# A change to a kernel

A Trainium2 kernel in raw Bass. Each change is traced through the code before it is run; then its result is given, and at the end why.

## The inputs

From the reference program:

~~~python
kernel_name = 'mk_metaformer_d1_conv_nchw256_r4_f9a9d7'
~~~

The reference program's inputs, by name, type and shape:

~~~text
x: float32 [8, 64, 32, 32]
L0_conv_w_in: float32 [16, 64]
L0_conv_w_out: float32 [64, 16]
L0_conv_bin_weights: float32 [16, 8, 3]
L0_ffn_gate_w: float32 [64, 16]
L0_ffn_gate_b: float32 [16]
L0_ffn_w1: float32 [16, 64, 128]
L0_ffn_w2: float32 [16, 64, 128]
L0_ffn_w3: float32 [16, 128, 64]
~~~

## The kernel

This version passes the check below. Parts that the changes do not touch are left out, as marked.

~~~python
from contextlib import ExitStack
import numpy as np
import concourse.bass as bass
from concourse import mybir
F32 = mybir.dt.float32
F16 = mybir.dt.float16
BF16 = mybir.dt.bfloat16
ALU = mybir.AluOpType
ACT = mybir.ActivationFunctionType
AX_X = mybir.AxisListType.X
B, C, H, W = 8, 64, 32, 32
M = 16
N_ANGLES, RADIUS_WIDTH, OVERLAP = 8, 8, 1.5
N_RADII = max(H // 2, W // 2) // RADIUS_WIDTH + 1
AR = N_ANGLES * N_RADII
E, HID = 16, 128
P = 128
G = B // 2
PIX = H * W
COLS = G * PIX
BLK = 512
NBLK = COLS // BLK
QUADS, KT, QPIX = 4, 2, PIX // 4
CHUNKS = 16
TOK = COLS * 2 // CHUNKS
SUB = TOK // P
# ... lines 27 to 40 stand in the diff
def first_chunk(c):
    return isinstance(c, int) and c == 0
def wait_past(eng, semaphore, value):
    if not isinstance(value, int) or value > 0:
        eng.wait_ge(semaphore, value)
def over_chunks(eng, chunk):
    chunk(0)
    with eng.Fori(1, CHUNKS) as c:
# ... lines 49 to 53 left out
def hartley_tables():
    xy = np.arange(QPIX)
# ... lines 56 to 68 left out
def bin_table():
# ... lines 70 to 73 left out
    theta = (np.arctan2(y, x) + f(np.pi)) % f(np.pi)
    ridx = np.clip(np.floor(r / f(RADIUS_WIDTH)).astype(np.int32), 0, N_RADII - 1)
    delta = np.pi / N_ANGLES
    half = OVERLAP * delta / 2.0
    centers = (np.arange(N_ANGLES, dtype=f) * f(delta) + f(delta / 2.0))[:, None, None]
    dist = np.abs(theta[None] - centers)
    w = np.clip(f(1.0) - dist / f(half), f(0.0), None) * (dist < f(half))
    w = w / (w.sum(axis=0, keepdims=True) + f(1e-8))
    full = w[:, None] * (ridx[None, None] == np.arange(N_RADII)[None, :, None, None])
    full = np.fft.ifftshift(full.astype(np.float64), axes=(-2, -1))
    flip = np.roll(full[:, :, ::-1, ::-1], 1, axis=(-2, -1))
    sym = (full + flip) / 2
    a = np.arange(QPIX)
    cols = [sym[:, :, 2 * (a // 16) + cls // 2, 2 * (a % 16) + cls % 2] for cls in range(4)]
    return np.ascontiguousarray(np.stack(cols, 2).reshape(AR, PIX).astype(f))
# ... lines 89 to 102 stand in the diff
        def sb(name, shape, dt=F32):
# ... lines 104 to 112 stand in the diff
        eps_conv, eps_ffn = sb("eps_conv", [P, 1]), sb("eps_ffn", [P, 1])
        w_in_bd = sb("w_in_bd", [P, 2 * M])
        w_out_bd = sb("w_out_bd", [P, 2 * M])
        w_out_all = sb("w_out_all", [P, P])
        w_outs = sb("w_outs", [P, 2, P])
        cw = sb("cw", [P, TOKW])
        bw_rows = sb("bw_rows", [AR, M])
        bw_cols = sb("bw_cols", [AR, B, M])
        shared = sb("shared", [P, 8, PIX])
        fwd, neg, inv = (shared[:, 2 * n:2 * n + 2, :].rearrange("p k (c n) -> p k c n", c=4) for n in range(3))
# ... lines 123 to 139 stand in the diff
        ct = sb("ct", [P, PTILES, TOKW])
        ssq1, std1, rstd1, rstd1_1 = (sb(n, [P, TILES]) for n in ("ssq1", "std1", "rstd1", "rstd1_1"))
        half_b = sb("half_b", [P, BLK])
        fold1 = sb("fold1", [P, 2, 2, QPIX])
# ... lines 144 to 146 left out
        proj = pw[:, :, :].rearrange("p a (u r) -> p (a u) r", r=2 * M)
        pwc = sb("pwc", [P, 2, BLK])
        mag = sb("mag", [P, 2, BLK])
        rmag, unit, unit1, zed = (scratch[:, k, :, :] for k in range(4))
        filt = sb("filt", [P, 4, QPIX])
# ... lines 152 to 167 stand in the diff
        hid_hi, hid_lo = (t[:, :, :].rearrange("p a n -> p (a n)").bitcast(F16).rearrange("p (k n) -> p k n", k=SLOTS)
                          for t in (filt, enh))
        ffn_hi, ffn_lo = sb("ffn_hi", [P, TOK], F16), sb("ffn_lo", [P, TOK], F16)
        res = sb("res", [P, 2 * P])
        bank = [ctx.enter_context(nc.psum_tensor(f"bank{i}", [P, BLK], F32)) for i in range(6)]
        sums = ctx.enter_context(nc.psum_tensor("sums", [P, 2, BLK], F32))
        bank += [sums[:, k, :] for k in range(2)]
        def sum_bank(c):
            return bank[6 + c % 2] if isinstance(c, int) else sums[:, bass.ds(c % 2, 1), :].rearrange("p o n -> p (o n)")
        in_win, in_wout, in_bw, in_cst, in_gate = (sem(n) for n in ("in_win", "in_wout", "in_bw", "in_cst", "in_gate"))
        in_x = [sem(f"in_x{n}") for n in range(NBLK)]
        in_fwd, in_neg, in_inv, in_bins = sem("in_fwd"), sem("in_neg"), sem("in_inv"), sem("in_bins")
        in_w1, in_w2, in_w3 = sem("in_w1"), sem("in_w2"), sem("in_w3")
# ... lines 181 to 200 stand in the diff
                             "hidlo_done"))
        down_done, ffnhi_done, ffn_done, fin_done, res_done, stored = (
            sem(n) for n in ("down_done", "ffnhi_done", "ffn_done", "fin_done", "res_done", "stored"))
        x_v = x.rearrange("(g h) c a b -> (h c) g (a b)", h=2)
# ... lines 205 to 216 stand in the diff
            sp.dma_start(fwd, t_fwd.rearrange("p (k c n) -> p k c n", k=KT, c=4)).then_inc(in_fwd, 16)
            sp.dma_start(neg, t_neg.rearrange("p (k c n) -> p k c n", k=KT, c=4)).then_inc(in_neg, 16)
            sp.dma_start(bins, t_bins).then_inc(in_bins, 16)
            for n, (w, raw) in enumerate(((w1, w1_raw), (w2, w2_raw))):
# ... lines 221 to 227 stand in the diff
            sp.wait_ge(wsplit, 1)
            sp.dma_start(sel_raw, t_sel.rearrange("p (e n) -> p e n", e=E)).then_inc(in_sel, 16)
            def store(c):
                sp.wait_ge(res_done, c + 2)
                g, q = c // (PIX // (2 * P)), c % (PIX // (2 * P))
                dst = out_v[:, bass.ds(g, 1), bass.ds(q * (2 * P), 2 * P)].rearrange("p o n -> p (o n)")
                sp.dma_start(dst, res[:, :]).then_inc(stored, 16)
            with sp.Fori(0, CHUNKS) as c:
                store(c)
            sp.wait_ge(stored, 16 * CHUNKS)
        @block.scalar
        def _(act):
            act.wait_ge(zeroed, 1)
            for h in range(2):
                act.dma_start(w_in_bd[h * C:(h + 1) * C, h * M:(h + 1) * M], w_in).then_inc(in_win, 16)
            for h in range(2):
                act.dma_start(w_out_bd[h * C:(h + 1) * C, h * M:(h + 1) * M], w_out).then_inc(in_wout, 16)
            act.dma_start(bw_rows[:, :], bin_w).then_inc(in_bw, 16)
            def squares(n):
                if n >= 2:
                    act.wait_ge(ssq1_done, n - 1)
                for k in range(2):
                    act.wait_ge(ct_ps, 2 * n + k + 1)
                    nc.scalar.activation(cen_sq[:, n % 2, k * 2 * P:(k + 1) * 2 * P].rearrange("p (u n) -> p u n", u=2),
                                         bank[(2 * n + k) % 6][:, 0:2 * TOKW].rearrange("p (u n) -> p u n", u=2)[:, :, 0:P],
                                         ACT.Square).then_inc(sq_done, 1)
            for n in range(NBLK):
                act.wait_ge(in_x[n], 16)
                for k in range(KT):
                    last = nc.scalar.copy(xq[:, (2 * n + k) * 2 * P:(2 * n + k + 1) * 2 * P].rearrange("p (q x y) -> p q x y", q=2, y=16),
                                          x_img[:, n, k, :, :, :])
# ... lines 259 to 265 stand in the diff
            act.wait_ge(eps_set, 2)
            act.wait_ge(ssq1_done, NBLK)
# ... lines 268 to 283 stand in the diff
                act.wait_ge(tok_done, n + 1)
                if n >= 2:
                    act.wait_ge(xp_ps, n - 1)
                nc.scalar.copy(parts[:, n % 2, :, 0, :], tok[:, n % 2, :, :]).then_inc(hi_done, 1)
            def transposed_out(n):
                act.wait_ge(xp_ps, n + 1)
                nc.scalar.copy(xp[:, 2 * n:2 * n + 2, :].rearrange("p c n -> p (c n)"),
                               bank[4 + n % 2][:, :].bitcast(F16)).then_inc(xp_done, 1)
            for n in range(NBLK + 3):
                if n < NBLK:
                    act.wait_ge(cen_done, n + 1)
                    if n >= 2:
                        act.wait_ge(ssq_done, n - 1)
                    nc.scalar.activation(cen_sq[:, n % 2, :].rearrange("p (u n) -> p u n", u=4), ct[:, 4 * n:4 * n + 4, 0:P],
                                         ACT.Square).then_inc(censq_done, 1)
                if 1 <= n <= NBLK:
                    cols = slice(BT * (n - 1), BT * n)
                    act.wait_ge(ssq_done, n)
                    nc.scalar.activation(std_t[:, cols], ssq[:, cols], ACT.Sqrt, bias=eps_ffn[:, :], scale=1.0 / C).then_inc(stdt_done, 1)
                if 2 <= n < NBLK + 2:
                    high(n - 2)
                if n >= 3:
                    transposed_out(n - 3)
# ... lines 307 to 314 stand in the diff
                wait_past(act, down_done, n - SLOTS + 1)
                nc.scalar.copy(hid_hi[:, e % SLOTS, :], hid[:, e % SLOTS, :]).then_inc(hidhi_done, 1)
            def chunk_sum(c):
                act.wait_ge(down_done, E * (c + 1))
                wait_past(act, fin_done, c)
                nc.scalar.activation(ffn_hi[:, :], sum_bank(c), ACT.Copy, scale=1.0 / (WSCALE * HSCALE)).then_inc(ffnhi_done, 1)
            def chunk(c):
                for e in range(E):
# ... lines 323 to 325 left out
                    nc.scalar.activation(gated[:, e % 2, :], bank[e % 2][:, :], ACT.Silu, scale=1.0 / WSCALE).then_inc(silu_done, 1)
# ... lines 327 to 331 left out
            for e in range(E - LO_LAG, E):
                high_part(CHUNKS - 1, e)
            chunk_sum(CHUNKS - 1)
        @block.tensor
        def _(pe):
            pe.wait_ge(in_cst, 16)
            pe.wait_ge(in_win, 16 * 2)
            nc.tensor.matmul(bank[7][:, 0:2 * M], centre, w_in_bd[:, :], start=True, stop=True).then_inc(w_ps, 1)
# ... lines 340 to 345 stand in the diff
                if m >= 6:
                    pe.wait_ge(ct_done, m - 5)
                for k in range(2):
                    col = (2 * m + k) * P
                    last = nc.tensor.matmul(bank[m % 6][:, k * TOKW:(k + 1) * TOKW], xq[:, col:col + P], cw[:, :], start=True, stop=True)
                last.then_inc(ct_ps, 1)
            pe.wait_ge(bw_set, 1)
            pe.wait_ge(in_bins, 16)
            pe.wait_ge(w_set, 2)
            for k in range(2):
                last = nc.tensor.matmul(bank[6 + k][:, :], bw_cols[:, :, :].rearrange("a b m -> a (b m)"),
                                        bins[:, k * BLK:(k + 1) * BLK], start=True, stop=True)
            last.then_inc(gain_done, 1)
# ... lines 359 to 361 left out
            for cls in range(4):
                for table, first_bank in ((fwd, 0), (neg, 2)):
                    dst = bank[first_bank + cls // 2][:, (cls % 2) * QPIX:(cls % 2 + 1) * QPIX]
                    for kt in range(KT):
                        last = nc.tensor.matmul(dst, fold2[:, cls, kt * P:(kt + 1) * P], table[:, kt, cls, :],
                                                start=(kt == 0), stop=(kt == KT - 1))
                if cls % 2:
                    last.then_inc(dft_done, 1)
            for cls in range(4):
                if cls % 2 == 0:
                    pe.wait_ge(filt_done, cls // 2 + 1)
                for kt in range(KT):
                    col = ((cls % 2) * KT + kt) * P
                    last = nc.tensor.transpose(bank[4 + cls // 2][:, col:col + P], filt[:, cls, kt * P:(kt + 1) * P], ident)
                if cls % 2:
                    last.then_inc(filt_tp, 1)
            pe.wait_ge(in_inv, 16)
            for cls in range(4):
                if cls % 2 == 0:
                    pe.wait_ge(filt_to, cls // 2 + 1)
                for kt in range(KT):
                    last = nc.tensor.matmul(bank[cls // 2][:, (cls % 2) * QPIX:(cls % 2 + 1) * QPIX], filt_t[:, cls, kt, :],
                                            inv[:, kt, cls, :], start=(kt == 0), stop=(kt == KT - 1))
                if cls % 2:
                    last.then_inc(inv_done, 1)
            pe.wait_ge(enh_done, 1)
# ... lines 388 to 399 stand in the diff
                if n >= 2:
                    pe.wait_ge(xp_done, n - 1)
                for s in range(BT):
                    last = nc.tensor.transpose(bank[4 + n % 2][:, :].bitcast(F16)[:, s * P:(s + 1) * P],
                                               parts[:, n % 2, s, :, :].rearrange("p a c -> p (a c)"), ident16[:, :])
                last.then_inc(xp_ps, 1)
            def logits(n):
                pe.wait_ge(xp_done, n + 1)
                for t in range(BT * n, BT * (n + 1)):
                    c, s = t // SUB, t % SUB
                    dst = bank[6 + t * E // BLK][:, t * E % BLK:t * E % BLK + E]
                    lhs = xp[:, c, s * P:(s + 1) * P]
# ... lines 412 to 454 stand in the diff
                if e == 0:
                    wait_past(pe, res_done, c)
                lhs = w3_parts[:, e, :, :].rearrange("p a c -> p (a c)")
                nc.tensor.matmul(sum_bank(c), lhs, hid_hi[:, e % SLOTS, :], start=(e == 0), stop=False)
                pe.wait_ge(hidlo_done, n + 1)
                if step is not None:
                    wait_past(pe, hid_done, step - 1)
                nc.tensor.matmul(sum_bank(c), lhs, hid_lo[:, e % SLOTS, :], start=False, stop=(e == E - 1)).then_inc(down_done, 1)
            def merge_parts(c):
                pe.wait_ge(ffn_done, c + 1)
                for h in range(2):
                    for part in (ffn_hi, ffn_lo):
                        cols = part[:, :].rearrange("p (j h n) -> p j h n", h=2, n=P)[:, :, h, :]
                        last = nc.tensor.matmul(sum_bank(c)[:, 0:2 * P], merge16[:, h, :], cols,
                                                start=(h == 0 and part is ffn_hi), stop=(h == 1 and part is ffn_lo))
                last.then_inc(fin_done, 1)
            def chunk(c):
                tokens = xp[:, bass.ds(c, 1), :].rearrange("p o n -> p (o n)")
                weights = dt[:, bass.ds(c, 1), :].rearrange("p o n -> p (o n)")
                for e in range(E):
# ... lines 475 to 477 left out
                    nc.tensor.matmul(bank[e % 2][:, :], w1_lo[:, e, :], tokens, start=False, stop=True).then_inc(h1_done, 1)
                    wait_past(pe, both_done, n - 1)
                    nc.tensor.matmul(bank[2 + e % 2][:, :], w2_hi[:, e, :], tokens, start=True, stop=False)
                    nc.tensor.matmul(bank[2 + e % 2][:, :], w2_lo[:, e, :], tokens, start=False, stop=True).then_inc(h2_done, 1)
                    if ce := before(c, e, DOWN_LAG):
                        down(*ce, step=n)
                    else:
                        wait_past(pe, hid_done, n - 1)
                    nc.tensor.matmul(bank[4 + e % 2][:, :], sel[:, e, :], weights, start=True, stop=True).then_inc(bcast_done, 1)
# ... lines 487 to 489 left out
            for e in range(E - DOWN_LAG, E):
                down(CHUNKS - 1, e)
            merge_parts(CHUNKS - 1)
        @block.vector
        def _(dve):
            own = [0]
            def step(ins):
                own[0] += 1
                ins.then_inc(dve_own, 1)
                dve.wait_ge(dve_own, own[0])
            nc.vector.memset(w_in_bd[:, :], 0.0)
            nc.vector.memset(w_out_bd[:, :], 0.0).then_inc(zeroed, 1)
            nc.vector.memset(eps_conv[:, :], EPS_CONV_LN).then_inc(eps_set, 1)
# ... lines 503 to 508 stand in the diff
            dve.wait_ge(in_bw, 16)
            nc.vector.tensor_copy(bw_cols[:, :, :], bw_rows[:, :].unsqueeze(1).to_broadcast([AR, B, M])).then_inc(bw_set, 1)
            dve.wait_ge(in_wout, 16 * 2)
            nc.vector.tensor_copy(w_out_all[:, :].rearrange("p (g m) -> p g m", g=G),
                                  w_out_bd[:, :].unsqueeze(1).to_broadcast([P, G, 2 * M])).then_inc(wide_set, 1)
            for m in range(PTILES // 2):
                dve.wait_ge(sq_done, m + 1)
                nc.vector.tensor_copy(ct[:, 2 * m:2 * m + 2, :].rearrange("p u n -> p (u n)"), bank[m % 6][:, 0:2 * TOKW]).then_inc(ct_done, 1)
                if m % 2:
                    n = m // 2
                    nc.vector.tensor_reduce(ssq1[:, BT * n:BT * (n + 1)], cen_sq[:, n % 2, :].rearrange("p (t c) -> p t c", c=C),
                                            AX_X, ALU.add).then_inc(ssq1_done, 1)
# ... lines 521 to 527 stand in the diff
                nc.vector.tensor_tensor(pairs[:, :, 0, :], fold1[:, :, 0, :], fold1[:, :, 1, :], ALU.add)
                return nc.vector.tensor_tensor(pairs[:, :, 1, :], fold1[:, :, 0, :], fold1[:, :, 1, :], ALU.subtract)
            quads = proj.rearrange("p (g a k b) r -> p a b g k r", g=G, a=2, b=2)
            for sign, op in enumerate((ALU.add, ALU.subtract)):
                for qy in range(2):
                    last = nc.vector.tensor_tensor(fold1[:, sign, qy, :].rearrange("p (k g r) -> p g k r", k=KT, g=G),
# ... lines 534 to 552 stand in the diff
            nc.vector.tensor_tensor(fold1[:, 0, :, :], even, odd, ALU.add)
            step(nc.vector.tensor_tensor(fold1[:, 1, :, :], even, odd, ALU.subtract))
            over_columns(enh[:, :, :]).then_inc(enh_done, 1)
            for n in range(NBLK + 2):
                if n < NBLK:
# ... lines 558 to 564 stand in the diff
                                            AX_X, ALU.add).then_inc(ssq_done, 1)
                if n >= 2:
                    b = n - 2
                    dve.wait_ge(stdt_done, b + 1)
                    nc.vector.reciprocal(rstd_t[:, BT * b:BT * (b + 1)], std_t[:, BT * b:BT * (b + 1)]).then_inc(rstdt_done, 1)
                    dve.wait_ge(rstdt_done, b + 1)
                    if b >= 2:
                        dve.wait_ge(lo_done, b - 1)
                    nc.vector.tensor_tensor(tok[:, b % 2, :, :].rearrange("p (u h) c -> p u h c", h=2), ct_cen[:, 4 * b:4 * b + 4, :, :],
# ... lines 574 to 613 stand in the diff
                dve.wait_ge(both_done, n + 1)
                wait_past(dve, hidlo_done, n - SLOTS + 1)
                nc.vector.tensor_tensor(hid[:, e % SLOTS, :], bank[4 + e % 2][:, :], both[e % SLOTS], ALU.mult).then_inc(hid_done, 1)
            def sum_low_part(c):
                dve.wait_ge(ffnhi_done, c + 1)
                nc.vector.scalar_tensor_tensor(ffn_lo[:, :], sum_bank(c), 1.0 / (WSCALE * HSCALE), ffn_hi[:, :],
                                               ALU.mult, ALU.subtract).then_inc(ffn_done, 1)
            def result(c):
# ... lines 622 to 625 left out
                nc.vector.tensor_tensor(res[:, :].rearrange("p (x q y) -> p q x y", q=2, y=16), quads, x1, ALU.add).then_inc(res_done, 1)
            def chunk(c):
                for e in range(E):
# ... lines 629 to 634 left out
                    nc.vector.tensor_tensor(both[e % SLOTS], bank[2 + e % 2][:, :], gated[:, e % 2, :], ALU.mult).then_inc(both_done, 1)
# ... lines 636 to 640 left out
            weigh(CHUNKS - 1, E - 1)
            sum_low_part(CHUNKS - 1)
            result(CHUNKS - 1)
        @block.gpsimd
        def _(pool):
            pool.wait_ge(rstd1_done, 1)
            nc.gpsimd.tensor_scalar(rstd1_1[:, :], rstd1[:, :], 1.0, None, ALU.add).then_inc(rstd1_1_done, 1)
            pool.wait_ge(rstd1_1_done, 1)
            for n in range(NBLK):
                nc.gpsimd.tensor_tensor(ct_cen[:, 4 * n:4 * n + 4, :, :], ct_cen[:, 4 * n:4 * n + 4, :, :],
                                        per_tile(rstd1_1[:, BT * n:BT * (n + 1)], C), ALU.mult).then_inc(base_done, 1)
            pool.wait_ge(in_gate, 16 * 3)
            nc.gpsimd.tensor_scalar(gate_raw[:, :], gate_raw[:, :], WSCALE, None, ALU.mult).then_inc(pool_own, 1)
            pool.wait_ge(pool_own, 1)
# ... lines 655 to 677 stand in the diff
                wait_past(pool, down_done, n - SLOTS + 1)
                nc.gpsimd.tensor_tensor(hid_lo[:, e % SLOTS, :], hid[:, e % SLOTS, :], hid_hi[:, e % SLOTS, :],
                                        ALU.subtract).then_inc(hidlo_done, 1)
# ... lines 681 to 686 left out
def kernel(**inputs):
# ... lines 688 to 691 left out
    tables = {"t_const": constant_tile(), "t_fwd": fwd, "t_neg": neg, "t_inv": inv, "t_bins": bin_table(), "t_sel": selector_table()}
# ... lines 693 to 706 left out
~~~

## The check

Each version is built for the chip and then run in the instruction-level simulator with its race detector on. The run must end, and the outputs must be finite and agree with the reference within bounds. A version can fail by a data race, a semaphore race, a deadlock, NaN or inf, wrong values, a read of memory that it has not written, or a refusal by the build. The simulator fills memory that was never written with NaN and refuses most reads of bytes that still belong to an earlier tile.

## Change 1, to the kernel above

~~~diff
--- before.py
+++ after.py
@@ -27,14 +27,16 @@
 TILES = CHUNKS * SUB
 BT = TILES // NBLK
 PTILES = TILES // 2
-TOKW = P + 2 * M
+TOKW = P + 2 * M + 2
 EPS_CONV_LN, EPS_FFN_LN, EPS_MAG = 1e-6, 1e-5, 1e-8
 SQRT_MIN = 2.0 ** -116
 WSCALE = 64.0
 HSCALE = 8.0
 FAR = 1e30
+EXP_AT = 3
 X1_BANKS = (0, 1, 6, 7)
 DPARTS = 3
+DROWS = DPARTS * 2 * E
 LO_LAG, DOWN_LAG = 1, 4
 SLOTS = 4
 FIN_AT = DOWN_LAG + 3
@@ -89,14 +91,14 @@
 def constant_tile():
     eye = np.eye(P)
     mean = np.kron(np.eye(2), np.full((C, C), 1.0 / C))
-    rev = np.broadcast_to(E - np.arange(E), (P, E))
+    rev = np.broadcast_to((E - np.arange(E))[None, :, None], (P, E, TILES)).reshape(P, -1)
     merge = np.zeros((2, C, 2, 2, C))
     for h in range(2):
         merge[:, np.arange(C), h, h, np.arange(C)] = 1
-    return np.ascontiguousarray(np.concatenate([eye, eye - mean, mean, rev, merge.reshape(P, 2 * P)], 1).astype(np.float32))
+    return np.ascontiguousarray(np.concatenate([eye, eye - mean, mean, merge.reshape(P, 2 * P), rev], 1).astype(np.float32))
 def selector_table():
-    sel = np.tile(np.eye(E), (DPARTS, 1))[:, :, None]
-    return np.ascontiguousarray(np.broadcast_to(sel, (DPARTS * E, E, P)).reshape(DPARTS * E, -1).astype(np.float32))
+    sel = np.tile(np.eye(E), (DPARTS * 2, 1))[:, :, None]
+    return np.ascontiguousarray(np.broadcast_to(sel, (DROWS, E, P)).reshape(DROWS, -1).astype(np.float32))
 def build(nc, x, w_in, w_out, bin_w, gate_w, gate_b, w1, w2, w3, t_const, t_fwd, t_neg, t_inv, t_bins, t_sel, out):
     ctx = ExitStack()
     with ctx:
@@ -104,9 +106,11 @@
             return ctx.enter_context(nc.sbuf_tensor(name, shape, dt))
         def sem(name):
             return ctx.enter_context(nc.semaphore(name))
-        cst = sb("cst", [P, 5 * P + E])
-        ident, centre, mean64, rev_iota = cst[:, 0:P], cst[:, P:2 * P], cst[:, 2 * P:3 * P], cst[:, 3 * P:3 * P + E]
-        merge = cst[:, 3 * P + E:5 * P + E].rearrange("p (h m) -> p h m", h=2)
+        cst = sb("cst", [P, 5 * P])
+        ident, centre, mean64 = cst[:, 0:P], cst[:, P:2 * P], cst[:, 2 * P:3 * P]
+        merge = cst[:, 3 * P:5 * P].rearrange("p (h m) -> p h m", h=2)
+        rev_raw = sb("rev_raw", [P, E * TILES])
+        rev_iota = sb("rev_iota", [P, E, TILES], BF16)
         ident16 = sb("ident16", [P, P], F16)
         merge16 = sb("merge16", [P, 2, P], F16)
         identb = sb("identb", [P, P], BF16)
@@ -123,17 +127,19 @@
         bins = shared[0:AR, 6, :]
         filt_t = shared[:, 7, :].rearrange("p (c k n) -> p c k n", c=4, k=KT)
         xp = shared[:, 0:4, :].rearrange("p a n -> p (a n)").bitcast(F16).rearrange("p (c n) -> p c n", c=CHUNKS)
-        dt = shared[0:DPARTS * E, 4:8, :].rearrange("p a n -> p (a n)").bitcast(BF16).rearrange("p (c n) -> p c n", c=CHUNKS)
+        dt = shared[0:DROWS, 4:8, :].rearrange("p a n -> p (a n)").bitcast(BF16).rearrange("p (c n) -> p c n", c=CHUNKS)
         gate_raw = sb("gate_raw", [P, E])
         gate_hi, gate_lo = sb("gate_hi", [P, E], F16), sb("gate_lo", [P, E], F16)
         gate_b_all = sb("gate_b_all", [P, E])
-        w1_raw, w2_raw = sb("w1_raw", [P, E, HID]), sb("w2_raw", [P, E, HID])
+        w1_raw = sb("w1_raw", [P, E, HID])
+        w23_raw = sb("w23_raw", [P, E * (HID + C)])
+        w2_raw = w23_raw[:, 0:E * HID].rearrange("p (e n) -> p e n", e=E)
+        w3_raw = w23_raw[:, E * HID:].rearrange("p (e n) -> p e n", e=E)
         w1_hi, w2_hi = sb("w1_hi", [P, E, HID], F16), sb("w2_hi", [P, E, HID], F16)
         w1_lo, w2_lo = sb("w1_lo", [P, E, HID], F16), sb("w2_lo", [P, E, HID], F16)
-        w3_raw = sb("w3_raw", [P, E, C])
         w3_parts = sb("w3_parts", [P, E, 2, C], F16)
-        sel_raw = w1_raw[0:DPARTS * E, :, :]
-        sel = sb("sel", [DPARTS * E, E, P], BF16)
+        sel_raw = w1_raw[0:DROWS, :, :]
+        sel = sb("sel", [DROWS, E, P], BF16)
         xs = sb("xs", [P, COLS])
         scratch = sb("scratch", [P, 4, 2, BLK])
         xq = scratch[:, :, :, :].rearrange("p a b n -> p (a b n)")
@@ -152,16 +158,19 @@
         enh = sb("enh", [P, 4, QPIX])
         cen_sq = sb("cen_sq", [P, 2, BLK])
         ssq = sb("ssq", [P, TILES])
+        mean1 = sb("mean1", [P, TILES])
         std_t, rstd_t = sb("std_t", [P, TILES]), sb("rstd_t", [P, TILES])
         tok = sb("tok", [P, 2, BT, C])
         parts = sb("parts", [P, 2, BT, 2, C], F16)
-        lg, lg2, cand, first, second = (t.rearrange("p k (t e) -> p (k t) e", e=E)
-                                        for t in (mag[:, :, :], rmag, unit, unit1, zed))
-        m1, m2, top = sb("m1", [P, TILES]), sb("m2", [P, TILES]), sb("top", [P, TILES])
-        gap, ratio, wt1, wt2 = (sb(n, [P, TILES]) for n in ("gap", "ratio", "wt1", "wt2"))
-        rest = second
-        disp = sb("disp", [P, TILES, E])
-        disp_parts = sb("disp_parts", [P, TILES, DPARTS, E], BF16)
+        lg, lg2 = (t.rearrange("p k (e t) -> p (k e) t", t=TILES) for t in (mag[:, :, :], rmag))
+        cand = sb("cand", [P, E, TILES], BF16)
+        chosen = sb("chosen", [P, 2, E, TILES], BF16)
+        m1, m2 = sb("m1", [P, TILES]), sb("m2", [P, TILES])
+        top = sb("top", [P, TILES], BF16)
+        gap, ratio, total = (sb(n, [P, TILES]) for n in ("gap", "ratio", "total"))
+        wt = sb("wt", [P, 2, TILES])
+        wt_parts = sb("wt_parts", [P, DPARTS, 2, TILES], BF16)
+        disp_parts = w23_raw[:, :].bitcast(BF16).rearrange("p (a k e t) -> p a k e t", a=DPARTS, k=2, e=E)
         gated = fold1[:, :, :, :].rearrange("p a b n -> p a (b n)")
         both = [t[:, k, :] for t in (pw, pwc) for k in range(2)]
         hid = power[:, :, :, :].rearrange("p a b n -> p (a b) n")
@@ -181,20 +190,20 @@
         zeroed, eps_set = sem("zeroed"), sem("eps_set")
         dve_own, pool_own = sem("dve_own"), sem("pool_own")
         id16_set, bw_set = sem("id16_set"), sem("bw_set")
-        wsplit = sem("wsplit")
+        wraw_done, whi_done, wsplit = sem("wraw_done"), sem("whi_done"), sem("wsplit")
         gate_set = sem("gate_set")
-        in_cw, wide_set, w_ps, w_set = (sem(n) for n in ("in_cw", "wide_set", "w_ps", "w_set"))
+        in_rev, in_cw, means_set, wide_set, w_ps, w_set = (sem(n) for n in ("in_rev", "in_cw", "means_set", "wide_set", "w_ps", "w_set"))
         xq_done, ct_ps, sq_done, ct_done, ssq1_done, std1_done, rstd1_done, rstd1_1_done, base_done = (
             sem(n) for n in ("xq_done", "ct_ps", "sq_done", "ct_done", "ssq1_done", "std1_done", "rstd1_done",
                              "rstd1_1_done", "base_done"))
         fold_done, dft_done, gain_done = (sem(n) for n in ("fold_done", "dft_done", "gain_done"))
-        pow_a, pow_sum, mag_done, filt_done, filt_tp, filt_to, inv_done = (
-            sem(n) for n in ("pow_a", "pow_sum", "mag_done", "filt_done", "filt_tp", "filt_to", "inv_done"))
-        odd_out, enh_done, x1_ps, x1_done = (sem(n) for n in ("odd_out", "enh_done", "x1_ps", "x1_done"))
+        pow_a, pow_sum, ln_done, mag_done, filt_done, filt_tp, filt_to, inv_done = (
+            sem(n) for n in ("pow_a", "pow_sum", "ln_done", "mag_done", "filt_done", "filt_tp", "filt_to", "inv_done"))
+        odd_out, enh_done, mean1_done, x1t_done, x1_ps, x1_done = (sem(n) for n in ("odd_out", "enh_done", "mean1_done", "x1t_done", "x1_ps", "x1_done"))
         cen_ps, cen_done, censq_done, ssq_done, stdt_done, rstdt_done = (
             sem(n) for n in ("cen_ps", "cen_done", "censq_done", "ssq_done", "stdt_done", "rstdt_done"))
         tok_done, hi_done, lo_done, xp_ps, xp_done = (sem(n) for n in ("tok_done", "hi_done", "lo_done", "xp_ps", "xp_done"))
-        in_sel, sel_set, dt_ps, dt_done = (sem(n) for n in ("in_sel", "sel_set", "dt_ps", "dt_done"))
+        in_sel, sel_set, dt_ps, dt_even, dt_odd = (sem(n) for n in ("in_sel", "sel_set", "dt_ps", "dt_even", "dt_odd"))
         lg_done, lg_out, gap_done, ratio_done, disp_done = (sem(n) for n in ("lg_done", "lg_out", "gap_done", "ratio_done", "disp_done"))
         h1_done, h2_done, bcast_done, silu_done, both_done, hid_done, hidhi_done, hidlo_done = (
             sem(n) for n in ("h1_done", "h2_done", "bcast_done", "silu_done", "both_done", "hid_done", "hidhi_done",
@@ -205,12 +214,16 @@
         out_v = out.rearrange("(g h) c a b -> (h c) g (a b)", h=2)
         x_img = xs[:, :].rearrange("p (n k x q y) -> p n k q x y", n=NBLK, k=KT, q=2, y=16)
         ct_cen = ct[:, :, 0:P].rearrange("p u (h c) -> p u h c", h=2)
+        weight_parts = ((w1_raw[:, :, :], w1_hi[:, :, :], w1_lo[:, :, :]), (w2_raw, w2_hi[:, :, :], w2_lo[:, :, :]),
+                        (w3_raw, w3_parts[:, :, 0, :], w3_parts[:, :, 1, :]))
+        def mean_cols(t):
+            return t.rearrange("p (h c) -> p h c", h=2)[:, :, 0]
         def per_tile(t, width):
             return t.rearrange("p (u h) -> p u h", h=2).unsqueeze(3).to_broadcast([P, t.shape[-1] // 2, 2, width])
         block = ctx.enter_context(nc.Block())
         @block.sync
         def _(sp):
-            sp.dma_start(cst[:, :], t_const).then_inc(in_cst, 16)
+            sp.dma_start(cst[:, :], t_const[:, 0:5 * P]).then_inc(in_cst, 16)
             sp.dma_start(cw[:, 0:P], t_const[:, P:2 * P]).then_inc(in_cw, 16)
             for n in range(NBLK):
                 sp.dma_start(xs[:, n * BLK:(n + 1) * BLK], x_v[:, n // 2, (n % 2) * BLK:(n % 2 + 1) * BLK]).then_inc(in_x[n], 16)
@@ -221,7 +234,8 @@
                 for h in range(2):
                     sp.dma_start(raw[h * C:(h + 1) * C, :, :], w).then_inc((in_w1, in_w2)[n], 16)
             sp.dma_start(inv, t_inv.rearrange("p (k c n) -> p k c n", k=KT, c=4)).then_inc(in_inv, 16)
-            sp.dma_start(w3_raw[:, :, :], w3).then_inc(in_w3, 16)
+            sp.dma_start(w3_raw, w3).then_inc(in_w3, 16)
+            sp.dma_start(rev_raw[:, :], t_const[:, 5 * P:]).then_inc(in_rev, 16)
             for h in range(2):
                 sp.dma_start(gate_raw[h * C:(h + 1) * C, :], gate_w).then_inc(in_gate, 16)
             sp.dma_start(gate_b_all[:, :], gate_b.rearrange("(o e) -> o e", o=1).to_broadcast([P, E])).then_inc(in_gate, 16)
@@ -259,7 +273,7 @@
                 last.then_inc(xq_done, 1)
                 if n == 0:
                     act.wait_ge(w_ps, 1)
-                    nc.scalar.copy(cw[:, P:TOKW], bank[7][:, 0:2 * M]).then_inc(w_set, 1)
+                    nc.scalar.copy(cw[:, P:P + 2 * M], bank[7][:, 0:2 * M]).then_inc(w_set, 1)
                 else:
                     squares(n - 1)
             squares(NBLK - 1)
@@ -268,16 +282,29 @@
             nc.scalar.activation(std1[:, :], ssq1[:, :], ACT.Sqrt, bias=eps_conv[:, :], scale=1.0 / C).then_inc(std1_done, 1)
             act.wait_ge(w_ps, 2)
             nc.scalar.copy(w_outs[:, :, :], bank[6][:, 0:2 * P].rearrange("p (a n) -> p a n", a=2)).then_inc(w_set, 1)
+            def high_weights(n):
+                raw, hi, _ = weight_parts[n]
+                act.wait_ge((in_w1, in_w2, in_w3)[n], (32, 32, 16)[n])
+                nc.scalar.activation(raw, raw, ACT.Copy, scale=WSCALE).then_inc(wraw_done, 1)
+                act.wait_ge(wraw_done, n + 1)
+                nc.scalar.copy(hi, raw).then_inc(whi_done, 1)
+            high_weights(0)
             for k in range(2):
                 act.wait_ge(dft_done, k + 1)
                 nc.scalar.activation(power[:, k, 0, :], bank[k][:, :], ACT.Square)
                 nc.scalar.activation(power[:, k, 1, :], bank[2 + k][:, :], ACT.Square).then_inc(pow_a, 1)
-            for k in range(2):
                 act.wait_ge(pow_sum, k + 1)
-                nc.scalar.activation(mag[:, k, :], pwc[:, k, :], ACT.Sqrt, scale=0.5).then_inc(mag_done, 1)
+                nc.scalar.activation(mag[:, k, :], pwc[:, k, :], ACT.Ln, scale=0.5).then_inc(ln_done, 1)
+                act.wait_ge(ln_done, k + 1)
+                nc.scalar.activation(rmag[:, k, :], mag[:, k, :], ACT.Exp, scale=-0.5).then_inc(mag_done, 1)
+            high_weights(1)
+            high_weights(2)
             for k in range(2):
                 act.wait_ge(filt_tp, k + 1)
                 nc.scalar.copy(filt_t[:, 2 * k:2 * k + 2, :, :], bank[4 + k][:, :].rearrange("p (c k n) -> p c k n", c=2, k=KT)).then_inc(filt_to, 1)
+                if k == 0:
+                    act.wait_ge(in_sel, 16)
+                    nc.scalar.copy(sel[:, :, :], sel_raw).then_inc(sel_set, 1)
             act.wait_ge(inv_done, 2)
             nc.scalar.copy(half_b[:, :], bank[1][:, :]).then_inc(odd_out, 1)
             def high(n):
@@ -307,8 +334,13 @@
             for n in range(NBLK):
                 act.wait_ge(x1_ps, n + 1)
                 nc.scalar.copy(xs[:, n * BLK:(n + 1) * BLK], bank[X1_BANKS[n % 4]][:, :]).then_inc(x1_done, 1)
-            act.wait_ge(gap_done, 1)
-            nc.scalar.activation(ratio[:, :], gap[:, :], ACT.Exp).then_inc(ratio_done, 1)
+                if n == EXP_AT:
+                    act.wait_ge(gap_done, 1)
+                    nc.scalar.activation(ratio[:, :], gap[:, :], ACT.Exp).then_inc(ratio_done, 1)
+            for n in range(1, CHUNKS // 2, 2):
+                act.wait_ge(dt_ps, n + 1)
+                nc.scalar.copy(dt[:, 2 * n:2 * n + 2, :].rearrange("p c n -> p (c n)"),
+                               bank[3][0:DROWS, :].bitcast(BF16)).then_inc(dt_odd, 1)
             def high_part(c, e):
                 n = E * c + e
                 act.wait_ge(hid_done, n + 1)
@@ -340,6 +372,7 @@
             pe.wait_ge(wide_set, 1)
             nc.tensor.matmul(bank[6][:, 0:2 * P], w_out_all[:, :], cst[:, P:3 * P], start=True, stop=True).then_inc(w_ps, 1)
             pe.wait_ge(in_cw, 16)
+            pe.wait_ge(means_set, 1)
             pe.wait_ge(w_set, 1)
             for m in range(PTILES // 2):
                 pe.wait_ge(xq_done, m // 2 + 1)
@@ -388,12 +421,14 @@
             def project_back(n):
                 g, qx = n // 2, n % 2
                 rows = slice(2 * M * g, 2 * M * (g + 1))
-                if n >= 4:
-                    pe.wait_ge(cen_done, n - 3)
+                if n >= 3:
+                    pe.wait_ge(cen_done, n - 2)
                 for u in range(4):
                     kt, qy = u // 2, u % 2
-                    last = nc.tensor.matmul(bank[n % 4][:, u * P:(u + 1) * P], enh[rows, 2 * qx + qy, kt * P:(kt + 1) * P],
-                                            w_outs[rows, 0, :], start=True, stop=True)
+                    lhs = enh[rows, 2 * qx + qy, kt * P:(kt + 1) * P]
+                    nc.tensor.matmul(bank[n % 3][:, u * P:(u + 1) * P], lhs, w_outs[rows, 0, :], start=True, stop=True)
+                    last = nc.tensor.matmul(bank[3][:, (4 * n + u) * 2:(4 * n + u + 1) * 2], lhs, mean_cols(w_outs[rows, 1, :]),
+                                            start=True, stop=True)
                 last.then_inc(cen_ps, 1)
             def transpose_parts(n):
                 pe.wait_ge(lo_done, n + 1)
@@ -412,43 +447,38 @@
                     nc.tensor.matmul(dst, lhs, gate_hi[:, :], start=True, stop=False)
                     last = nc.tensor.matmul(dst, lhs, gate_lo[:, :], start=False, stop=True)
                 last.then_inc(lg_done, 1)
-            for n in range(4):
+            for n in range(3):
                 project_back(n)
             pe.wait_ge(id16_set, 1)
             pe.wait_ge(gate_set, 1)
             for n in range(NBLK):
-                if n + 4 < NBLK:
-                    project_back(n + 4)
+                if n + 3 < NBLK:
+                    project_back(n + 3)
                 transpose_parts(n)
                 if n >= 1:
                     logits(n - 1)
             logits(NBLK - 1)
             for n in range(NBLK):
-                g, qx = n // 2, n % 2
-                rows = slice(2 * M * g, 2 * M * (g + 1))
-                dst = bank[X1_BANKS[n % 4]]
+                pe.wait_ge(x1t_done, n + 1)
                 if n == 2:
                     pe.wait_ge(lg_out, 1)
                 if n >= 4:
                     pe.wait_ge(x1_done, n - 3)
-                nc.tensor.matmul(dst[:, :], w_outs[rows, 1, :],
-                                 enh[rows, 2 * qx:2 * qx + 2, :].rearrange("p q (k n) -> p k q n", k=KT), start=True, stop=False)
-                for k in range(KT):
-                    nc.tensor.matmul(dst[:, k * 2 * P:(k + 1) * 2 * P], mean64, x_img[:, n, k, :, :, :], start=False, stop=False)
                 for u in range(4):
-                    last = nc.tensor.matmul(dst[:, u * P:(u + 1) * P], ct[:, 4 * n + u, 0:P], ident, start=False, stop=(u == 3))
+                    last = nc.tensor.transpose(bank[X1_BANKS[n % 4]][:, u * P:(u + 1) * P], ct[:, 4 * n + u, 0:P], ident)
                 last.then_inc(x1_ps, 1)
             pe.wait_ge(disp_done, 1)
             for n in range(CHUNKS // 2):
                 if n >= 2:
-                    pe.wait_ge(dt_done, n - 1)
+                    pe.wait_ge((dt_even, dt_odd)[n % 2], n // 2)
                 for s in range(2 * SUB):
-                    last = nc.tensor.transpose(bank[2 + n % 2][0:DPARTS * E, :].bitcast(BF16)[:, s * P:(s + 1) * P],
-                                               disp_parts[:, 2 * SUB * n + s, :, :].rearrange("p a e -> p (a e)"), identb[:, :])
+                    last = nc.tensor.transpose(bank[2 + n % 2][0:DROWS, :].bitcast(BF16)[:, s * P:(s + 1) * P],
+                                               disp_parts[:, :, :, :, 2 * SUB * n + s].rearrange("p a k e -> p (a k e)"), identb[:, :])
                 last.then_inc(dt_ps, 1)
             pe.wait_ge(wsplit, 3)
             pe.wait_ge(sel_set, 1)
-            pe.wait_ge(dt_done, CHUNKS // 2)
+            pe.wait_ge(dt_even, CHUNKS // 4)
+            pe.wait_ge(dt_odd, CHUNKS // 4)
             def down(c, e, step=None):
                 n = E * c + e
                 pe.wait_ge(hidhi_done, n + 1)
@@ -503,6 +533,7 @@
             nc.vector.memset(eps_ffn[:, :], EPS_FFN_LN).then_inc(eps_set, 1)
             nc.vector.memset(res[:, :], 0.0).then_inc(res_done, 1)
             dve.wait_ge(in_cst, 16)
+            nc.vector.tensor_copy(cw[:, P + 2 * M:TOKW], mean_cols(mean64)).then_inc(means_set, 1)
             nc.vector.tensor_copy(ident16[:, :], ident)
             nc.vector.tensor_copy(merge16[:, :, :], merge)
             nc.vector.tensor_copy(identb[:, :], ident).then_inc(id16_set, 1)
@@ -521,7 +552,7 @@
             dve.wait_ge(std1_done, 1)
             nc.vector.reciprocal(rstd1[:, :], std1[:, :]).then_inc(rstd1_done, 1)
             dve.wait_ge(rstd1_done, 1)
-            step(nc.vector.tensor_tensor(proj.rearrange("p u (h m) -> p u h m", h=2), ct[:, :, P:TOKW].rearrange("p u (h m) -> p u h m", h=2),
+            step(nc.vector.tensor_tensor(proj.rearrange("p u (h m) -> p u h m", h=2), ct[:, :, P:P + 2 * M].rearrange("p u (h m) -> p u h m", h=2),
                                          per_tile(rstd1[:, :], M), ALU.mult))
             def over_columns(out_tile):
                 pairs = out_tile.rearrange("p (a b) n -> p a b n", a=2)
@@ -534,19 +565,22 @@
                                                    quads[:, 0, qy, :, :, :], quads[:, 1, qy, :, :, :], op)
             step(last)
             over_columns(fold2[:, :, :]).then_inc(fold_done, 1)
-            for k in range(2):
+            def power_sum(k):
                 dve.wait_ge(pow_a, k + 1)
                 step(nc.vector.tensor_tensor(pw[:, k, :], power[:, k, 0, :], power[:, k, 1, :], ALU.add))
                 nc.vector.tensor_scalar(pwc[:, k, :], pw[:, k, :], 2 * SQRT_MIN, None, ALU.max).then_inc(pow_sum, 1)
-            dve.wait_ge(gain_done, 1)
-            for k in range(2):
+            def apply_filter(k):
                 dve.wait_ge(mag_done, k + 1)
-                step(nc.vector.reciprocal(rmag[:, k, :], mag[:, k, :]))
                 step(nc.vector.tensor_tensor(unit[:, k, :], bank[k][:, :], rmag[:, k, :], ALU.mult))
                 step(nc.vector.scalar_tensor_tensor(unit1[:, k, :], pw[:, k, :], 0.0, unit[:, k, :], ALU.is_equal, ALU.add))
                 step(nc.vector.scalar_tensor_tensor(zed[:, k, :], unit1[:, k, :], EPS_MAG, bank[k][:, :], ALU.mult, ALU.add))
                 nc.vector.tensor_tensor(filt[:, 2 * k:2 * k + 2, :].rearrange("p c n -> p (c n)"), zed[:, k, :], bank[6 + k][:, :],
                                         ALU.mult).then_inc(filt_done, 1)
+            power_sum(0)
+            dve.wait_ge(gain_done, 1)
+            apply_filter(0)
+            power_sum(1)
+            apply_filter(1)
             dve.wait_ge(inv_done, 2)
             dve.wait_ge(odd_out, 1)
             even, odd = bank[0][:, :].rearrange("p (q n) -> p q n", q=2), half_b[:, :].rearrange("p (q n) -> p q n", q=2)
@@ -558,7 +592,10 @@
                     dve.wait_ge(cen_ps, n + 1)
                     dve.wait_ge(base_done, n + 1)
                     nc.vector.tensor_tensor(ct[:, 4 * n:4 * n + 4, 0:P], ct[:, 4 * n:4 * n + 4, 0:P],
-                                            bank[n % 4][:, :].rearrange("p (u n) -> p u n", u=4), ALU.add).then_inc(cen_done, 1)
+                                            bank[n % 3][:, :].rearrange("p (u n) -> p u n", u=4), ALU.add).then_inc(cen_done, 1)
+                if n == NBLK:
+                    nc.vector.tensor_tensor(mean1[:, :].rearrange("p (u h) -> p u h", h=2), bank[3][:, 0:TILES].rearrange("p (u h) -> p u h", h=2),
+                                            ct[:, :, P + 2 * M:TOKW], ALU.add).then_inc(mean1_done, 1)
                 if 1 <= n <= NBLK:
                     dve.wait_ge(censq_done, n)
                     nc.vector.tensor_reduce(ssq[:, BT * (n - 1):BT * n], cen_sq[:, (n - 1) % 2, :].rearrange("p (t c) -> p t c", c=C),
@@ -574,40 +611,48 @@
                                             per_tile(rstd_t[:, BT * b:BT * (b + 1)], C), ALU.mult).then_inc(tok_done, 1)
             dve.wait_ge(lg_done, NBLK)
             dve.wait_ge(in_gate, 16 * 3)
+            dve.wait_ge(in_rev, 16)
+            step(nc.vector.tensor_copy(rev_iota[:, :, :].rearrange("p e t -> p (e t)"), rev_raw[:, :]))
             half = TILES // 2
             for k in range(2):
-                last = nc.vector.scalar_tensor_tensor(lg[:, k * half:(k + 1) * half, :],
-                                                      bank[6 + k][:, :].rearrange("p (t e) -> p t e", e=E), 1.0 / WSCALE,
-                                                      gate_b_all[:, :].unsqueeze(1).to_broadcast([P, half, E]), ALU.mult, ALU.add)
+                last = nc.vector.scalar_tensor_tensor(lg[:, :, k * half:(k + 1) * half],
+                                                      bank[6 + k][:, :].rearrange("p (t e) -> p e t", e=E), 1.0 / WSCALE,
+                                                      gate_b_all[:, :].unsqueeze(2).to_broadcast([P, E, half]), ALU.mult, ALU.add)
             last.then_inc(lg_out, 1)
             dve.wait_ge(lg_out, 1)
             def over_experts(t):
-                return t.unsqueeze(2).to_broadcast([P, TILES, E])
-            def first_of_largest(onehot, logit, largest):
-                step(nc.vector.tensor_reduce(largest[:, :], logit[:, :, :], AX_X, ALU.max))
+                return t.unsqueeze(1).to_broadcast([P, E, TILES])
+            def largest_of(t, largest):
+                return nc.vector.tensor_reduce(largest[:, :], t[:, :, :].rearrange("p e t -> p t e"), AX_X, ALU.max)
+            def first_of(onehot, logit, largest):
                 step(nc.vector.tensor_tensor(cand[:, :, :], logit[:, :, :], over_experts(largest[:, :]), ALU.is_equal))
-                step(nc.vector.tensor_tensor(cand[:, :, :], cand[:, :, :], rev_iota.unsqueeze(1).to_broadcast([P, TILES, E]), ALU.mult))
-                step(nc.vector.tensor_reduce(top[:, :], cand[:, :, :], AX_X, ALU.max))
-                step(nc.vector.tensor_tensor(onehot[:, :, :], cand[:, :, :], over_experts(top[:, :]), ALU.is_equal))
-            first_of_largest(first, lg, m1)
-            step(nc.vector.scalar_tensor_tensor(lg2[:, :, :], first[:, :, :], -FAR, lg[:, :, :], ALU.mult, ALU.add))
-            first_of_largest(second, lg2, m2)
+                step(nc.vector.tensor_tensor(cand[:, :, :], cand[:, :, :], rev_iota[:, :, :], ALU.mult))
+                step(largest_of(cand, top))
+                step(nc.vector.tensor_tensor(onehot, cand[:, :, :], over_experts(top[:, :]), ALU.is_equal))
+            step(largest_of(lg, m1))
+            first_of(chosen[:, 0, :, :], lg, m1)
+            step(nc.vector.scalar_tensor_tensor(lg2[:, :, :], chosen[:, 0, :, :], -FAR, lg[:, :, :], ALU.mult, ALU.add))
+            step(largest_of(lg2, m2))
             nc.vector.tensor_tensor(gap[:, :], m2[:, :], m1[:, :], ALU.subtract).then_inc(gap_done, 1)
+            first_of(chosen[:, 1, :, :], lg2, m2)
             dve.wait_ge(ratio_done, 1)
-            step(nc.vector.tensor_scalar(wt2[:, :], ratio[:, :], 1.0, WSCALE / HSCALE, ALU.add, ALU.mult))
-            step(nc.vector.reciprocal(wt1[:, :], wt2[:, :]))
-            step(nc.vector.tensor_tensor(wt2[:, :], wt1[:, :], ratio[:, :], ALU.mult))
-            step(nc.vector.tensor_tensor(first[:, :, :], first[:, :, :], over_experts(wt1[:, :]), ALU.mult))
-            step(nc.vector.tensor_tensor(second[:, :, :], second[:, :, :], over_experts(wt2[:, :]), ALU.mult))
-            step(nc.vector.tensor_tensor(disp[:, :, :], first[:, :, :], second[:, :, :], ALU.add))
-            step(nc.vector.tensor_copy(disp_parts[:, :, 0, :], disp[:, :, :]))
-            step(nc.vector.tensor_tensor(rest[:, :, :], disp[:, :, :], disp_parts[:, :, 0, :], ALU.subtract))
-            step(nc.vector.tensor_copy(disp_parts[:, :, 1, :], rest[:, :, :]))
-            nc.vector.tensor_tensor(disp_parts[:, :, 2, :], rest[:, :, :], disp_parts[:, :, 1, :], ALU.subtract).then_inc(disp_done, 1)
-            for n in range(CHUNKS // 2):
+            step(nc.vector.tensor_scalar(total[:, :], ratio[:, :], 1.0, WSCALE / HSCALE, ALU.add, ALU.mult))
+            step(nc.vector.reciprocal(wt[:, 0, :], total[:, :]))
+            step(nc.vector.tensor_tensor(wt[:, 1, :], wt[:, 0, :], ratio[:, :], ALU.mult))
+            step(nc.vector.tensor_copy(wt_parts[:, 0, :, :], wt[:, :, :]))
+            step(nc.vector.tensor_tensor(wt[:, :, :], wt[:, :, :], wt_parts[:, 0, :, :], ALU.subtract))
+            step(nc.vector.tensor_copy(wt_parts[:, 1, :, :], wt[:, :, :]))
+            step(nc.vector.tensor_tensor(wt_parts[:, 2, :, :], wt[:, :, :], wt_parts[:, 1, :, :], ALU.subtract))
+            dve.wait_ge(wsplit, 3)
+            for k in range(2):
+                for part in range(DPARTS):
+                    last = nc.vector.tensor_tensor(disp_parts[:, part, k, :, :], chosen[:, k, :, :], over_experts(wt_parts[:, part, k, :]),
+                                                   ALU.mult)
+            last.then_inc(disp_done, 1)
+            for n in range(0, CHUNKS // 2, 2):
                 dve.wait_ge(dt_ps, n + 1)
                 nc.vector.tensor_copy(dt[:, 2 * n:2 * n + 2, :].rearrange("p c n -> p (c n)"),
-                                      bank[2 + n % 2][0:DPARTS * E, :].bitcast(BF16)).then_inc(dt_done, 1)
+                                      bank[2][0:DROWS, :].bitcast(BF16)).then_inc(dt_even, 1)
             def weigh(c, e):
                 n = E * c + e
                 dve.wait_ge(bcast_done, n + 1)
@@ -655,23 +700,20 @@
             nc.gpsimd.tensor_copy(gate_hi[:, :], gate_raw[:, :]).then_inc(pool_own, 1)
             pool.wait_ge(pool_own, 2)
             nc.gpsimd.tensor_tensor(gate_lo[:, :], gate_raw[:, :], gate_hi[:, :], ALU.subtract).then_inc(gate_set, 1)
-            for n, (raw, hi, lo, loaded) in enumerate((
-                    (w1_raw[:, :, :], w1_hi[:, :, :], w1_lo[:, :, :], 2), (w2_raw[:, :, :], w2_hi[:, :, :], w2_lo[:, :, :], 2),
-                    (w3_raw[:, :, :], w3_parts[:, :, 0, :], w3_parts[:, :, 1, :], 1))):
-                pool.wait_ge((in_w1, in_w2, in_w3)[n], 16 * loaded)
-                nc.gpsimd.tensor_scalar(raw, raw, WSCALE, None, ALU.mult).then_inc(pool_own, 1)
-                pool.wait_ge(pool_own, 3 + 2 * n)
-                nc.gpsimd.tensor_copy(hi, raw).then_inc(pool_own, 1)
-                pool.wait_ge(pool_own, 4 + 2 * n)
+            for n, (raw, hi, lo) in enumerate(weight_parts):
+                pool.wait_ge(whi_done, n + 1)
                 nc.gpsimd.tensor_tensor(lo, raw, hi, ALU.subtract).then_inc(wsplit, 1)
-            pool.wait_ge(in_sel, 16)
-            nc.gpsimd.tensor_copy(sel[:, :, :], sel_raw).then_inc(sel_set, 1)
             for n in range(NBLK):
                 pool.wait_ge(hi_done, n + 1)
                 if n >= 2:
                     pool.wait_ge(xp_ps, n - 1)
                 nc.gpsimd.tensor_tensor(parts[:, n % 2, :, 1, :], tok[:, n % 2, :, :], parts[:, n % 2, :, 0, :],
                                         ALU.subtract).then_inc(lo_done, 1)
+            pool.wait_ge(mean1_done, 1)
+            for n in range(NBLK):
+                pool.wait_ge(tok_done, n + 1)
+                nc.gpsimd.tensor_tensor(ct_cen[:, 4 * n:4 * n + 4, :, :], ct_cen[:, 4 * n:4 * n + 4, :, :],
+                                        per_tile(mean1[:, BT * n:BT * (n + 1)], C), ALU.add).then_inc(x1t_done, 1)
             def low_part(c, e):
                 n = E * c + e
                 pool.wait_ge(hidhi_done, n + 1)
~~~

### Trace

1. Inventory, in diff order.
- Constants: `TOKW` 160 to 162, `EXP_AT = 3`, `DROWS = 96`.
- `constant_tile` moves `merge` to columns 384:640 and widens `rev` to 1024 columns. `selector_table` has 96 rows.
- `cst` shrinks; `rev_raw` and `rev_iota` are new.
- `dt` and `sel` take 96 rows; `w2_raw`/`w3_raw` share `w23_raw`.
- Router buffers are expert-major, partly BF16; `disp_parts` aliases `w23_raw`.
- Semaphores: `wraw_done`, `whi_done`, `in_rev`, `means_set`, `ln_done`, `mean1_done`, `x1t_done`, `dt_even`, `dt_odd`.
- ScalarE takes the weight scaling, high parts, `sel` copy, Ln/Exp and odd `dt` copies; its gate Exp moves to n == 3.
- PE: `project_back` uses banks 0 to 2 plus mean columns in bank 3; x1 becomes four transposes per block; `dt` transposes use 96 rows.
- DVE: `means_set` copy, interleaved filter, `mean1`, new top-2 code. Pool: low weights only, plus adding `mean1` to `ct_cen`.

2. Space. The printed buffers sum as follows: constants and small weights through `bw_cols` 12,752 B; `shared` 32,768; gates 192; w1/w23 raw 20,480; hi/lo 16,384; `w3_parts` and `sel` 8,192; `xs` and `scratch` 32,768; `ct` 32\*162\*4 = 20,736; four statistics 1,024; `half_b` and `fold1` 6,144. The unseen declarations of `fold2`, `power` and `pw` must hold about 16,384 from their uses. Then five 4 KiB buffers 20,480, `ssq`..`rstd_t` 1,024, `tok` and `parts` 8,192, `cand` and `chosen` 6,144, `m1`..`wt_parts` 2,688, `ffn_*` and `res` 3,072. The total is about 209,424 B against about 212,800 B usable. It fits, with an inferred part of 16 KiB.

3. Who writes `cw[:, 160:162]`? DVE does: `mean_cols(mean64)` picks cst columns 256 and 320, after `in_cst`. PE waits `means_set`, `in_cw` and `w_set` before m = 0. The pair of tiles takes 324 of 512 columns in a bank. The DVE copy `bank[m % 6][:, 0:2 * TOKW]` carries the means into `ct[:, :, 160:162]`, and `proj` reads only P:P+32.

4. Weight path. Could there be a cycle through `sel_raw`? ScalarE runs `high_weights(0)` before `dft_done`, and 1 and 2 before `filt_tp`. Pool reaches `whi_done` 1 after the gate loads, which SP issues before `wait_ge(wsplit, 1)`. Pool's `lo` gives wsplit 1, SP loads `sel_raw` over `w1_raw`, and ScalarE copies it after `in_sel`. Nothing there waits on a later ScalarE instruction. Counts 32, 32, 16 match the loads. Overwriting `w1_raw` is safe, because whi_done 1 precedes the Pool read that raised wsplit.

5. Filter. For k=0: `dft_done` 1, squares of banks 0 and 2, `pow_a` 1, DVE `pow_sum` 1, Ln, Exp, `mag_done` 1, then `apply_filter(0)`. For k=1, ScalarE waits `pow_sum` 2, which DVE reaches after `apply_filter(0)`; that needs only `gain_done` and `mag_done` 1. No cycle. exp(-0.5 ln(pwc/2)) is the reciprocal of the old square root; at the floor ln is about -80 and exp(40) is finite. `rmag` covers part of `xq`, whose PE reads ended before ScalarE passed its `ct_ps` waits. Inverse writes to bank 0 wait `filt_to` 1, after both readers of bank 0; bank 1 waits `filt_to` 2.

6. `project_back`. n=0,1,2 fill banks 0,1,2; n=3 waits `cen_done` 1; n=7 waits `cen_done` 5, bank 1, last read by cen(4). `transpose_parts(0)` needs tok(0), reached in DVE trip 2, needing `cen_ps` 3: already issued. `transpose_parts(1)` needs `cen_ps` 4, given by project_back(3). Bank 3 columns run from 0:2 to (31\*2):64, matching `TILES` and the (u h) order.

7. Bank 3 row tiles. n=1 uses rows 0:32 and n=2 uses rows 32:64, with no wait between, and both write bank 3 in all quadrants. The Trainium skill's PSUM page says different row tiles must not write one bank at once, and that a collision at 1-2 columns gives silently wrong sums. Between the last bank-3 write of n=1 and the first of n=2 lies one bank-2 matmul of 128 columns, on n=2's own row tile. It occupies that tile first, and the earlier two-column write was issued before it; the page on TensorE says matmuls start and end in program order. So the two tiny writes are spaced, though by no semaphore. For 3 to 4 and 5 to 6, K=128 transposes intervene. This is a real exposure on silicon; the columns are disjoint, so no bytes race. It stays open as a risk.

8. `mean1` at n == 8: DVE waited `cen_ps` 8 in trip 7, so bank 3 is complete, and PE next touches it after `disp_done`. One PSUM and one SBUF input: legal. Pool adds after `mean1_done` and `tok_done` n+1, the latter implying the Square's and `tok`'s reads of those `ct` tiles are finished. PE waits `x1t_done` n+1. The sum is centred x times (rstd+1), plus the centred projection, plus both means: the old x1.

9. x1 banks. Banks 0 and 1 were last read by cen(6) and cen(7), before `mean1_done`. Banks 6 and 7 wait `lg_out`. n=4 waits `x1_done` 1. ScalarE at n=3 waits `gap_done`; DVE reaches it without any x1 result. No cycle.

10. Moving the Exp weakens `ratio_done`: it now implies only four `xs` copies. Does h1 overwrite bank 0 or 1 early? PE waits `dt_odd` 4, incremented by ScalarE after its whole x1 loop. DVE `result` follows `bcast_done`, behind that same wait.

11. Router. `lg` is (16, 64); half k reads bank 6+k as 16x32 with t outer, correct for t\*16 offsets. `cand` times `rev_iota` gives integers up to 16, exact in BF16, so `top` is exact. Its `tensor_reduce` is a max into BF16; the Trainium skill does not say that a builder refuses this, and a max accumulates no rounding. Every dependent pair has a `step` or, for `lg`, the wait on `lg_out`, and `in_rev` precedes the iota copy.

12. Dispatch. 3\*2\*16\*64 = 6144 BF16 fills the 3072 fp32 of `w23_raw`; `dve.wait_ge(wsplit, 3)` follows all raw reads. Weight parts times one-hot are exact. At fixed t, (a k e) has strides 2048, 1024, 64, merging to step 64, count 96. Output is 96 rows by 1024 BF16, a full bank. `sel` repeats eye six times in that order.

13. `dt` reuse: n=2 waits `dt_even` 1, n=3 `dt_odd` 1, n=7 `dt_odd` 3; the end waits 4 and 4, with four copies on each side. `shared` slices 4, 5 and 7 were last read by the inverse and slice 6 (`bins`) by the gain matmuls, well before.

14. Weighing. Orders, counts, shapes and values close. The riskiest new access is DVE's overwriting of the raw weights by `disp_parts`, closed by `dve.wait_ge(wsplit, 3)`. What remains is bank 3 shared by row tiles (B) and the BF16 max (H), neither certain. The forecast is that the version passes.

Verdict before the run: it passes the check (chance of passing: 66 in 100).

### Result

The version failed with a data race.

~~~text
PsumBankConflict: PSUM bank conflict (core 0): PE WRITE(bank3) and the earlier PE WRITE(bank3) both use PSUM bank 3, partitions 0-31, and nothing orders them: the earlier instruction is PE instruction #84 and engine PE is only synchronized with PE instructions through #68. PSUM collision: two Tensor Engine matmuls from different row tiles (stationary operands at SBUF partitions 0 and 32, tiling mode 32x128) write the same PSUM bank quadrant (partitions 0-127 and 0-127) without ordering. The PE array runs different row tiles of one tiling mode concurrently; on trn2 this is NRT error 1004 (PSUM_COLLISION) at 4 or more fp32 columns per matmul and silently wrong sums at 1-2 columns.
Prior Instruction I-698 :  PE Matmult out=[dt.float32@bank3_set+14:[[512, 128], [1, 2]]] in=[dt.float32@w_outs_set+128:[[256, 32], [64, 2]], dt.float32@enh_set+896:[[1024, 32], [1, 128]]] start_tensor_calc=True stop_tensor_calc=True tile_size=(32, 128) tile_position=(0, 0)  update:S[cen_ps]++1
Current Instruction I-700 :  PE Matmult out=[dt.float32@bank3_set+16:[[512, 128], [1, 2]]] in=[dt.float32@w_outs_set+8320:[[256, 32], [64, 2]], dt.float32@enh_set+32768:[[1024, 32], [1, 128]]] start_tensor_calc=True stop_tensor_calc=True tile_size=(32, 128) tile_position=(32, 0) 
~~~

## Trying a fix

Step 7 found this and left it open: I-698 closes n=1 from partition 0 at bank3+14, and I-700 opens n=2 from partition 32 at bank3+16. PE is synchronized only through #68, not #84. Each row-tile change (n=2, 4, 6) needs a completion wait on `cen_ps`.

~~~diff
--- before.py
+++ after.py
@@ -424,4 +424,6 @@
                 if n >= 3:
                     pe.wait_ge(cen_done, n - 2)
+                if n >= 2 and n % 2 == 0:
+                    pe.wait_ge(cen_ps, n)
                 for u in range(4):
                     kt, qy = u // 2, u % 2
~~~

`cen_ps` reaches n on the last matmul of `project_back(n - 1)`, already issued, so waits for 2, 4 and 6 cannot deadlock. Each stands before the first bank 3 write of the new row tile; n=3, 5, 7 keep their predecessor's tile. Later increments follow the wait. No buffer or count changes. The remaining risk is a second fault hidden behind this early stop, in the router, the `dt` path or numerical agreement. Chance of passing: 81 in 100.

The patched version passed the check.

The run confirms that the waits on `cen_ps` order the bank 3 writes well enough to pass, and the check reported no second fault behind them; the patched version was not run on a chip. The patch cures the fault. Each wait also holds back the first matmul into `bank[n % 3]`, which does not need it. Whether n=4 and n=6 needed their waits was not tested alone.

## Why change 1 failed

The deciding rule is in the message and in the Trainium skill's PSUM page: different row tiles may not write one PSUM bank at the same time, and software must order them. The conflict goes by bank and quadrant, so disjoint columns do not help.

Before the change, `project_back` wrote only `bank[n % 4]`, and a bank came round again only after a wait on `cen_done`.

On a chip the page gives silently wrong sums at 1-2 columns for colliding writes. Whether this spaced pair overlaps in time was not run and stays unclear.

The trace in hindsight. Step 7 found the exact pair and the rule, then argued it away: "So the two tiny writes are spaced, though by no semaphore." It took the TensorE page's order of starts and ends for separation. The same page says matmuls on different row tiles run concurrently, starting about 4 ns apart, and the PSUM page leaves the synchronisation to software. It also treated the intervening matmul as a barrier, though that one sits on row tile 32 and does not make I-700 wait for tile 0's write to complete. "the columns are disjoint, so no bytes race" applied a byte test where the rule just quoted goes by bank. `rows` changing from 0:32 to 32:64 between n=1 and n=2, with `bank[3]` constant and no wait, was enough to forecast the data race.

Step 14 then ranked it as merely open and named the `disp_parts` overwrite as the riskiest access. The second risk it left open, the BF16 max, still stands in the patched version, which built and passed.

To carry over. When a change makes matmuls from different row tiles of one tiling mode write the same quadrant of one PSUM bank, require a wait on the completion of the earlier tile's write or an explicit drain before the later tile writes there; disjoint columns, program order or a matmul in between on the later row tile does not supply that ordering.
